# A change to a kernel

A Trainium2 kernel in Tile for eight cores. Each change is traced through the code before it is run; then its result is given, and at the end why.

## The reference

~~~python
import numpy as np
import jax
import jax.numpy as jnp
def _softmax(x, axis=-1):
    return jax.nn.softmax(x, axis=axis)
def _gelu(x):
    return jax.nn.gelu(x, approximate=True)
def _silu(x):
    return jax.nn.silu(x)
def _sigmoid(x):
    return jax.nn.sigmoid(x)
def _layernorm(x, axis=-1, eps=1e-05):
    m = jnp.mean(x, axis=axis, keepdims=True)
    v = jnp.var(x, axis=axis, keepdims=True)
    return (x - m) / jnp.sqrt(v + eps)
def _scatter_add(tgt, idx, src, axis=0):
    return tgt.at[idx].add(src)
def _segment_sum(src, seg, n):
    return jax.ops.segment_sum(src, seg, n)
kernel_name = 'mk_conv_preact_d1_conv_nchw256_r2_d849b3'
def setup_float32(seed: int=0):
    np.random.seed(seed)
    _w = jnp.asarray
    def _rec_inputs():
        import jax
        import jax.numpy as jnp
        _gk = jax.random.key(0)
        x = -0.0002091 + 1 * jax.random.normal(jax.random.fold_in(_gk, 1), (32, 128, 56, 56), jnp.float32)
        return x
    x = _rec_inputs()
    def _L0_conv_setup():
        import jax, jax.numpy as jnp
        import numpy as np
        THRESHOLD = 0.05
        def _quantize(weight, Wp, Wn):
            max_val = jnp.max(jnp.abs(weight))
            safe_max = jnp.where(max_val > 0, max_val, jnp.ones_like(max_val))
            w_norm = jnp.where(max_val > 0, weight / safe_max, weight)
            delta = THRESHOLD * jnp.max(jnp.abs(w_norm))
            tern = jnp.where(w_norm > delta, 1.0, jnp.where(w_norm < -delta, -1.0, 0.0)).astype(weight.dtype)
            wq = jnp.where(tern > 0, Wp[0] * tern, jnp.where(tern < 0, Wn[0] * tern, tern))
            return wq
        key = jax.random.key(0)
        k1, k2, k3 = jax.random.split(key, 3)
        x = jax.random.normal(k1, (32, 128, 56, 56), dtype=jnp.float32)
        weight = jax.random.normal(k2, (128, 128, 3, 3), dtype=jnp.float32) * 0.05
        bias = jax.random.normal(k3, (128,), dtype=jnp.float32) * 0.01
        Wp = jnp.ones((1,), dtype=jnp.float32)
        Wn = jnp.ones((1,), dtype=jnp.float32)
        return {'x': x, 'weight': weight, 'bias': bias, 'Wp': Wp, 'Wn': Wn}
    _L0_conv_all = _L0_conv_setup()
    _L0_conv_in = {k: v for k, v in _L0_conv_all.items() if k in ('weight', 'bias', 'Wp', 'Wn')}
    del _L0_conv_all
    return {'x': x, 'L0_conv_weight': _L0_conv_in['weight'], 'L0_conv_bias': _L0_conv_in['bias'], 'L0_conv_Wp': _L0_conv_in['Wp'], 'L0_conv_Wn': _L0_conv_in['Wn']}
def reference_float32(x, L0_conv_weight, L0_conv_bias, L0_conv_Wp, L0_conv_Wn):
    import jax
    import jax.numpy as jnp
    def _L0_conv_ref(x, weight, bias, Wp, Wn):
        import jax, jax.numpy as jnp
        import numpy as np
        THRESHOLD = 0.05
        def _quantize(weight, Wp, Wn):
            max_val = jnp.max(jnp.abs(weight))
            safe_max = jnp.where(max_val > 0, max_val, jnp.ones_like(max_val))
            w_norm = jnp.where(max_val > 0, weight / safe_max, weight)
            delta = THRESHOLD * jnp.max(jnp.abs(w_norm))
            tern = jnp.where(w_norm > delta, 1.0, jnp.where(w_norm < -delta, -1.0, 0.0)).astype(weight.dtype)
            wq = jnp.where(tern > 0, Wp[0] * tern, jnp.where(tern < 0, Wn[0] * tern, tern))
            return wq
        wq = _quantize(weight, Wp, Wn)
        out = jax.lax.conv_general_dilated(x, wq, window_strides=(1, 1), padding=((1, 1), (1, 1)), lhs_dilation=(1, 1), rhs_dilation=(1, 1), dimension_numbers=('NCHW', 'OIHW', 'NCHW'), feature_group_count=1)
        return out + bias[None, :, None, None]
    def _gn(v, G=32, eps=1e-05):
        B_, C_, H_, W_ = v.shape
        g = v.reshape(B_, G, C_ // G, H_, W_)
        m = jnp.mean(g, axis=(2, 3, 4), keepdims=True)
        s = jnp.var(g, axis=(2, 3, 4), keepdims=True)
        return ((g - m) / jnp.sqrt(s + eps)).reshape(v.shape)
    def _ln_c(v, eps=1e-06):
        m = jnp.mean(v, axis=1, keepdims=True)
        s = jnp.var(v, axis=1, keepdims=True)
        return (v - m) / jnp.sqrt(s + eps)
    def _ln_t(v, eps=1e-05):
        m = jnp.mean(v, axis=-1, keepdims=True)
        s = jnp.var(v, axis=-1, keepdims=True)
        return (v - m) / jnp.sqrt(s + eps)
    def _to_tokens(v):
        B_, C_, H_, W_ = v.shape
        return v.reshape(B_, C_, H_ * W_).transpose(0, 2, 1)
    def _from_tokens(t, like):
        B_, C_, H_, W_ = like.shape
        return t.transpose(0, 2, 1).reshape(B_, C_, H_, W_)
    x = x + _L0_conv_ref(_gn(x), L0_conv_weight, L0_conv_bias, L0_conv_Wp, L0_conv_Wn)
    return x
_drawn_inputs = setup_float32
def setup_float32(seed=0):
    import zlib
    import numpy as np
    out = dict(_drawn_inputs(seed))
    spreads = {}
    factors = {'L0_conv_bias': 174.019}
    for name, (base, spread) in spreads.items():
        noise = np.random.default_rng([zlib.crc32(name.encode()), seed]).standard_normal(out[name].shape)
        drawn = base * np.exp(spread * noise) if base else spread * noise
        out[name] = jnp.asarray(drawn.astype(out[name].dtype))
    for name, factor in factors.items():
        out[name] = (out[name] * factor).astype(out[name].dtype)
    return out
def setup_inputs():
    return {k: jnp.asarray(v).astype(jnp.bfloat16) for k, v in setup_float32(0).items()}
def reference(**inputs):
    out = reference_float32(**{k: v.astype(jnp.float32) for k, v in inputs.items()})
    return jax.tree.map(lambda v: v.astype(jnp.bfloat16), out)
~~~

## The kernel

This version passes the check below.

~~~python
import math
import numpy as np
import concourse.bass as bass
from concourse import mybir
from concourse.masks import make_identity
from concourse.libnrt import ArmIdentity, get_fabric
BF = mybir.dt.bfloat16
F32 = mybir.dt.float32
ACT = mybir.ActivationFunctionType
ALU = mybir.AluOpType
AX = mybir.AxisListType
ET = mybir.EngineType
N_CORES = 8
NS = 4
H = 56
HW = H * H
CH = 8 * H
NCH = HW // CH
PW = H + 2
EPS = 1e-5
THR = float(np.float32(0.05))
ACT_CHUNKS = (0, 4)
DVE_CHUNKS = tuple(c for c in range(NCH) if c not in ACT_CHUNKS)
UNITS = [[(0, 4), (4, 4)] + [(8 * i, 8) for i in range(1, 7)]] + [[(8 * i, 8) for i in range(7)]] * 3
ROUNDS = [(0, r, n) for r, n in UNITS[0]]
ROUNDS += [(1, 0, 16), (1, 16, 16), (1, 32, 24)]
ROUNDS += [(2, 0, 24), (2, 24, 32), (3, 0, 24), (3, 24, 32)]
SLOT = [0, 1, 2, 0]
DUMMY_A, DUMMY_B, DUMMY_C = 8, 8, 8
def input_shard_spec():
    return {"x": (("core_a", "core_b", "hbm"), None, None, None)}
_BY_LOGICAL = {}
def _chip(arm):
    if not _BY_LOGICAL:
        for k in range(128):
            a = ArmIdentity(k, n=128)
            _BY_LOGICAL[a.logical] = a.pa
    base = arm.logical - arm.logical % N_CORES
    return [_BY_LOGICAL[base + r] for r in range(N_CORES)]
def kernel(tc, ins, outs):
    nc = tc.nc
    x, w, bias = ins["x"], ins["L0_conv_weight"], ins["L0_conv_bias"]
    wp, wn = ins["L0_conv_Wp"], ins["L0_conv_Wn"]
    xv = x.rearrange("n c h w -> n c (h w)")
    ov = outs[0].rearrange("(r n) c h w -> n c r (h w)", n=NS)
    fabric = get_fabric()
    with tc.sbuf_pool(name="const", bufs=1) as cp, \
         tc.sbuf_pool(name="work", bufs=2) as wk, \
         tc.psum_pool(name="ps", bufs=5) as pp, \
         tc.psum_pool(name="ps1", bufs=1) as pt:
        xr = cp.tile([128, NS, HW], BF, name="xr")
        recv = cp.tile([128, 3, 7, HW], BF, name="recv")
        wraw = cp.tile([128, 128 * 9], BF, name="wraw")
        wq = cp.tile([128, 9, 128], BF, name="wq")
        wT = cp.tile([128, 9, 128], BF, name="wT")
        wb = cp.tile([128, 9, 128], BF, name="wb")
        wa = cp.tile([128, 9, 128], BF, name="wa")
        ident = cp.tile([128, 128], BF, name="ident")
        gm = cp.tile([128, 128], F32, name="gm")
        gm0 = cp.tile([128, 128], F32, name="gm0")
        biasb = cp.tile([128, 1], BF, name="biasb")
        wpn = cp.tile([128, 2], BF, name="wpn")
        wpnf = cp.tile([128, 2], F32, name="wpnf")
        biasf = cp.tile([128, 1], F32, name="biasf")
        epst = cp.tile([128, 1], F32, name="epst")
        thr2 = cp.tile([128, 2], F32, name="thr2")
        ones1 = cp.tile([1, 128], BF, name="ones1")
        junk = cp.tile([128, CH], BF, name="junk")
        mx = cp.tile([128, 1], BF, name="mx")
        m1 = cp.tile([1, 1], BF, name="m1")
        dpn = cp.tile([128, 2], F32, name="dpn")
        asum = cp.tile([128, len(ACT_CHUNKS), 2], F32, name="asum")
        xns = [cp.tile([128, PW * PW], BF, name=f"xn{i}") for i in range(2)]
        tp = pt.tile([128, 9, 128], BF, name="tp")
        sm = pt.tile([128, 512], F32, name="sm")
        def stats_chunk(st, j, i, c):
            nc.vector.bn_stats(out=st[:, i, :], in_=xr[:, j, c * CH:(c + 1) * CH])
        def stats_act(i):
            c = ACT_CHUNKS[i]
            xc = xr[:, 0, c * CH:(c + 1) * CH]
            nc.scalar.activation(out=junk[:], in_=xc, func=ACT.Identity, scale=1.0 / HW,
                                 accum_out=asum[:, i, 0:1])
            nc.scalar.activation(out=junk[:], in_=xc, func=ACT.Square, scale=1.0 / math.sqrt(HW),
                                 accum_out=asum[:, i, 1:2])
        def moments(j, st, n):
            mv = wk.tile([128, 2], F32, name="mv")
            nc.vector.bn_aggr(out=mv[:], in_=st[:, :n, :].rearrange("p a b -> p (a b)"))
            nc.vector.scalar_tensor_tensor(out=mv[:, 1:2], in0=mv[:, 0:1], scalar=mv[:, 0:1], in1=mv[:, 1:2],
                                           op0=ALU.mult, op1=ALU.add)
            return mv
        def coefs(gp):
            gs = wk.tile([128, 2], F32, name="gs")
            nc.vector.tensor_copy(gs[:], gp)
            ng = wk.tile([128, 4], F32, name="ng")
            nc.vector.scalar_tensor_tensor(out=ng[:, 0:1], in0=gs[:, 0:1], scalar=gs[:, 0:1], in1=gs[:, 1:2],
                                           op0=ALU.mult, op1=ALU.subtract)
            nc.scalar.activation(out=ng[:, 1:2], in_=ng[:, 0:1], func=ACT.Sqrt, bias=epst[:], scale=-1.0)
            nc.vector.reciprocal(out=ng[:, 2:3], in_=ng[:, 1:2])
            return gs, ng
        def nbias(gs, ng):
            nc.vector.scalar_tensor_tensor(out=ng[:, 3:4], in0=gs[:, 0:1], scalar=-1.0, in1=ng[:, 2:3],
                                           op0=ALU.mult, op1=ALU.mult)
        def xview(j):
            return xr[:, j, :].rearrange("p (h w) -> p h w", w=H)
        def pad(j):
            return xns[j % 2][:].rearrange("p (h w) -> p h w", w=PW)
        def norm_act(j, ng, a, b):
            nc.scalar.activation(out=pad(j)[:, 1 + a:1 + b, 1:57], in_=xview(j)[:, a:b, :], func=ACT.Identity,
                                 bias=ng[:, 3:4], scale=ng[:, 2:3])
        def conv(j, r, n):
            ps = pp.tile([128, 8, H], F32, name="cps")
            for k in range(9):
                kh, kw = divmod(k, 3)
                nc.tensor.matmul(ps[:, :n, :], lhsT=wq[:, k, :], rhs=pad(j)[:, r + kh:r + kh + n, kw:kw + H],
                                 start=(k == 0), stop=(k == 8))
            return ps
        def evac(j, r, n, ps):
            xc = xr[:, j, r * H:(r + n) * H]
            nc.vector.scalar_tensor_tensor(out=xc, in0=ps[:, :n, :].rearrange("p a b -> p (a b)"),
                                           scalar=biasf[:], in1=xc, op0=ALU.add, op1=ALU.add)
        def dummy(n):
            for _ in range(n):
                nc.tensor.matmul(sm[:, 256:384], lhsT=ident[:], rhs=ident[:], start=True, stop=True)
        with tc.manual_schedule(engines={ET.PE, ET.DVE, ET.Activation, ET.SP}):
            def ld(eng, a, b):
                eng.dma_start(out=xr[:, 0, a * CH:b * CH], in_=xv[0, :, a * CH:b * CH])
            nc.sync.dma_start(out=wraw[:], in_=w.rearrange("o i a b -> o (i a b)"))
            ld(nc.scalar, 0, 1)
            ld(nc.sync, 1, 3)
            ld(nc.scalar, 3, 5)
            ld(nc.sync, 5, 7)
            with nc.allow_non_contiguous_dma(reason="tiny parameter vectors"):
                nc.sync.dma_start(out=wpn[:, 0:1], in_=wp.rearrange("(c o) -> c o", o=1).to_broadcast([128, 1]))
                nc.sync.dma_start(out=wpn[:, 1:2], in_=wn.rearrange("(c o) -> c o", o=1).to_broadcast([128, 1]))
                nc.sync.dma_start(out=biasb[:], in_=bias.rearrange("(c o) -> c o", o=1))
            for j in range(1, NS):
                nc.sync.dma_start(out=xr[:, j, :], in_=xv[j, :, :])
            make_identity(nc, ident[:])
            nc.vector.memset(epst[:], EPS)
            nc.vector.memset(gm[:], 0.25)
            gv = gm[:].rearrange("p (g u) -> p g u", u=4)
            nc.gpsimd.affine_select(out=gv, in_=gv, pattern=[[-4, 32], [0, 4]], compare_op=ALU.is_ge,
                                    fill=0.0, base=0, channel_multiplier=1)
            nc.gpsimd.affine_select(out=gv, in_=gv, pattern=[[4, 32], [0, 4]], compare_op=ALU.is_ge,
                                    fill=0.0, base=3, channel_multiplier=-1)
            nc.scalar.activation(out=dpn[:, 0:1], in_=epst[:], func=ACT.Sqrt)
            nc.vector.memset(thr2[:, 0:1], THR)
            nc.vector.memset(thr2[:, 1:2], -THR)
            nc.vector.memset(ones1[:], 1.0)
            for t in xns:
                nc.vector.memset(t[:, 0:PW + 1], 0.0)
                nc.vector.memset(t[:, PW * PW - PW - 1:PW * PW], 0.0)
                edge = t[:, 2 * PW - 1:2 * PW - 1 + 56 * PW].rearrange("p (h w) -> p h w", w=PW)
                nc.vector.memset(edge[:, :, 0:2], 0.0)
            nc.vector.tensor_scalar(out=gm0[:], in0=gm[:], scalar1=len(DVE_CHUNKS) / NCH, scalar2=None, op0=ALU.mult)
            wv = wraw[:].rearrange("o (i k) -> o i k", k=9)
            for k in range(9):
                nc.tensor.transpose(tp[:, k, :], wv[:, :, k], ident[:])
            nc.vector.tensor_reduce(out=mx[:], in_=wraw[:], axis=AX.X, op=ALU.max, apply_absolute_value=True)
            st = wk.tile([128, NCH, 6], F32, name="st")
            stats_chunk(st, 0, 0, DVE_CHUNKS[0])
            stats_chunk(st, 0, 1, DVE_CHUNKS[1])
            stats_chunk(st, 0, 2, DVE_CHUNKS[2])
            stats_act(0)
            nc.scalar.copy(wT[:], tp[:])
            stats_chunk(st, 0, 3, DVE_CHUNKS[3])
            dummy(DUMMY_A)
            nc.tensor.matmul(sm[0:1, 0:128], lhsT=mx[:], rhs=ident[:], start=True, stop=True)
            dummy(DUMMY_B)
            nc.vector.reduce_max(out=m1[:], in_=sm[0:1, 0:128], axis=AX.X)
            nc.tensor.matmul(sm[:, 128:129], lhsT=ones1[:], rhs=m1[:], start=True, stop=True)
            dummy(DUMMY_C)
            stats_act(1)
            nc.scalar.copy(wpnf[:], wpn[:])
            nc.scalar.copy(biasf[:], biasb[:])
            for i in range(4, len(DVE_CHUNKS)):
                stats_chunk(st, 0, i, DVE_CHUNKS[i])
            nc.vector.tensor_tensor(out=dpn[:], in0=sm[:, 128:129].to_broadcast([128, 2]), in1=thr2[:], op=ALU.mult)
            mv = moments(0, st, len(DVE_CHUNKS))
            gp = sm[:, 130:132]
            for i in range(len(ACT_CHUNKS)):
                nc.tensor.matmul(gp, lhsT=gm[:], rhs=asum[:, i, :], start=(i == 0), stop=False)
            nc.tensor.matmul(gp, lhsT=gm0[:], rhs=mv[:], start=False, stop=True)
            def quant(a, b):
                nc.vector.tensor_scalar(out=wb[:, a:b, :], in0=wT[:, a:b, :], scalar1=dpn[:, 1:2],
                                        scalar2=wpnf[:, 1:2], op0=ALU.is_lt, op1=ALU.mult)
                nc.vector.tensor_scalar(out=wa[:, a:b, :], in0=wT[:, a:b, :], scalar1=dpn[:, 0:1],
                                        scalar2=wpnf[:, 0:1], op0=ALU.is_gt, op1=ALU.mult)
                nc.vector.tensor_tensor(out=wq[:, a:b, :], in0=wa[:, a:b, :], in1=wb[:, a:b, :], op=ALU.subtract)
            quant(0, 3)
            gs, ng = coefs(gp)
            nc.vector.tensor_scalar(out=pad(0)[:, 1:7, 1:57], in0=xview(0)[:, 0:6, :], scalar1=gs[:, 0:1],
                                    scalar2=ng[:, 2:3], op0=ALU.subtract, op1=ALU.mult)
            nbias(gs, ng)
            quant(3, 9)
            for a, b in [(6, 17), (17, 33), (33, 49), (49, 56)]:
                norm_act(0, ng, a, b)
            for j in range(NS):
                units = UNITS[j]
                todo = list(range(NCH))
                for u, (r, n) in enumerate(units):
                    ps = conv(j, r, n)
                    evac(j, r, n, ps)
                    if j + 1 == NS:
                        continue
                    if u == 0:
                        st = wk.tile([128, NCH, 6], F32, name="st")
                    if u >= len(units) - 7:
                        for c in todo[:2]:
                            stats_chunk(st, j + 1, c, c)
                        todo = todo[2:]
                    if u == len(units) - 4:
                        mv = moments(j + 1, st, NCH)
                    if u == len(units) - 3:
                        gp = sm[:, 132 + 2 * j:134 + 2 * j]
                        nc.tensor.matmul(gp, lhsT=gm[:], rhs=mv[:], start=True, stop=True)
                        gs, ng = coefs(gp)
                        nbias(gs, ng)
                        norm_act(j + 1, ng, 0, 28)
                        norm_act(j + 1, ng, 28, 56)
        groups = [list(range(N_CORES))]
        pid = nc.sync.partition_id()
        half = [(1, 4), (4, 8)]
        def px(r, n):
            return slice(r * H, (r + n) * H)
        for part in range(2):
            rounds = [t for t in ROUNDS if t[0] // 2 == part]
            used = sorted({SLOT[j] for j, _, _ in rounds})
            with tc.collective(replica_groups=groups, sems=2 * len(rounds), alternate_barrier_sems=True,
                               shared_outs=[recv[:, s, :, :] for s in used]) as cc:
                cc.wait_entry_barrier(synchronizes=[])
                for arm in tc.SwitchCoreId([ET.Pool], n=128):
                    rk = arm.logical % N_CORES
                    peers = _chip(arm)
                    root = peers[0]
                    masks = [fabric.get_dma_mask(p.rid, int(p.se_id), root.rid, int(root.se_id)) for p in peers]
                    for k, (j, r, n) in enumerate(rounds):
                        if rk == 0:
                            for h, (lo, hi) in enumerate(half):
                                inc = sum(m.bit_count() for m in masks[lo:hi])
                                cc.wait_inc(cc.sems[2 * k + h], inc,
                                            acquire=[recv[:, SLOT[j], lo - 1:hi - 1, px(r, n)]])
                        else:
                            h = 0 if rk < half[0][1] else 1
                            cc.remote_dma(recv[:, SLOT[j], rk - 1, px(r, n)], xr[:, j, px(r, n)],
                                          remote_sem=cc.sems[2 * k + h], pid=root.pnc, routing_id=root.rid,
                                          dma_engine_mask=masks[rk])
            with tc.manual_schedule(engines={ET.SP}):
                with tc.If(pid == 0):
                    for j, r, n in rounds:
                        nc.sync.dma_start(out=ov[j, :, 0, px(r, n)], in_=xr[:, j, px(r, n)])
                        for lo, hi in half:
                            nc.sync.dma_start(out=ov[j, :, lo:hi, px(r, n)],
                                              in_=recv[:, SLOT[j], lo - 1:hi - 1, px(r, n)])
~~~

## The check

Each version is built for the chip and then run in the instruction-level simulator with its race detector on. The run must end, and the outputs must be finite and agree with the reference within bounds. A version can fail by a data race, a semaphore race, a deadlock, NaN or inf, wrong values, a read of memory that it has not written, or a refusal by the build. The simulator fills memory that was never written with NaN and refuses most reads of bytes that still belong to an earlier tile. Tile gives a tile its slot at its first write; tiles of one tag take their slots in the order in which the code first writes them, while other ready work may be reordered; a deadlock over slots is found when the kernel is built.

## Change 1, to the kernel above

~~~diff
--- before.py
+++ after.py
@@ -19,14 +19,15 @@
 PW = H + 2
 EPS = 1e-5
 THR = float(np.float32(0.05))
-ACT_CHUNKS = (0, 4)
-DVE_CHUNKS = tuple(c for c in range(NCH) if c not in ACT_CHUNKS)
-UNITS = [[(0, 4), (4, 4)] + [(8 * i, 8) for i in range(1, 7)]] + [[(8 * i, 8) for i in range(7)]] * 3
+N_ACT = 4
+N_DVE = NCH - N_ACT
+UNITS = [[(0, 5), (5, 5), (10, 6)] + [(8 * i, 8) for i in range(2, 7)]] + [[(8 * i, 8) for i in range(7)]] * 3
 ROUNDS = [(0, r, n) for r, n in UNITS[0]]
-ROUNDS += [(1, 0, 16), (1, 16, 16), (1, 32, 24)]
-ROUNDS += [(2, 0, 24), (2, 24, 32), (3, 0, 24), (3, 24, 32)]
+ROUNDS += [(j, r, n) for j in (1, 2) for r, n in ((0, 16), (16, 16), (32, 16), (48, 8))]
+ROUNDS += [(3, r, n) for r, n in ((0, 16), (16, 16), (32, 24))]
 SLOT = [0, 1, 2, 0]
-DUMMY_A, DUMMY_B, DUMMY_C = 8, 8, 8
+PART = [0, 0, 0, 1]
+DUMMY_A, DUMMY_B, DUMMY_C = 2, 12, 12
 def input_shard_spec():
     return {"x": (("core_a", "core_b", "hbm"), None, None, None)}
 _BY_LOGICAL = {}
@@ -57,44 +58,49 @@
         wa = cp.tile([128, 9, 128], BF, name="wa")
         ident = cp.tile([128, 128], BF, name="ident")
         gm = cp.tile([128, 128], F32, name="gm")
-        gm0 = cp.tile([128, 128], F32, name="gm0")
+        gmb = cp.tile([128, 128], BF, name="gmb")
+        diag = cp.tile([128, 128], BF, name="diag")
+        onesb = cp.tile([128, 128], BF, name="onesb")
         biasb = cp.tile([128, 1], BF, name="biasb")
         wpn = cp.tile([128, 2], BF, name="wpn")
         wpnf = cp.tile([128, 2], F32, name="wpnf")
         biasf = cp.tile([128, 1], F32, name="biasf")
         epst = cp.tile([128, 1], F32, name="epst")
         thr2 = cp.tile([128, 2], F32, name="thr2")
-        ones1 = cp.tile([1, 128], BF, name="ones1")
-        junk = cp.tile([128, CH], BF, name="junk")
-        mx = cp.tile([128, 1], BF, name="mx")
-        m1 = cp.tile([1, 1], BF, name="m1")
+        junk = cp.tile([128, 2 * CH], BF, name="junk")
+        mx = cp.tile([128, 1], F32, name="mx")
+        mall = cp.tile([128, 1], F32, name="mall")
         dpn = cp.tile([128, 2], F32, name="dpn")
-        asum = cp.tile([128, len(ACT_CHUNKS), 2], F32, name="asum")
+        asum = cp.tile([128, 2, 4], F32, name="asum")
         xns = [cp.tile([128, PW * PW], BF, name=f"xn{i}") for i in range(2)]
         tp = pt.tile([128, 9, 128], BF, name="tp")
         sm = pt.tile([128, 512], F32, name="sm")
+        xs = pp.tile([128, 8, H], F32, name="cps")[:, 0:2, :].rearrange("p a b -> p (a b)")
         def stats_chunk(st, j, i, c):
             nc.vector.bn_stats(out=st[:, i, :], in_=xr[:, j, c * CH:(c + 1) * CH])
-        def stats_act(i):
-            c = ACT_CHUNKS[i]
-            xc = xr[:, 0, c * CH:(c + 1) * CH]
-            nc.scalar.activation(out=junk[:], in_=xc, func=ACT.Identity, scale=1.0 / HW,
-                                 accum_out=asum[:, i, 0:1])
-            nc.scalar.activation(out=junk[:], in_=xc, func=ACT.Square, scale=1.0 / math.sqrt(HW),
-                                 accum_out=asum[:, i, 1:2])
-        def moments(j, st, n):
-            mv = wk.tile([128, 2], F32, name="mv")
-            nc.vector.bn_aggr(out=mv[:], in_=st[:, :n, :].rearrange("p a b -> p (a b)"))
+        def square_act(a, b, col):
+            nc.scalar.activation(out=junk[:, :(b - a) * CH], in_=xr[:, 0, a * CH:b * CH], func=ACT.Square,
+                                 scale=1.0 / math.sqrt(N_DVE * CH), accum_out=asum[:, 1, col:col + 1])
+        def sum_pe(c):
+            q = CH // 4
+            for i in range(4 * c, 4 * c + 4):
+                nc.tensor.matmul(xs, lhsT=gmb[:], rhs=xr[:, 0, i * q:(i + 1) * q], start=(i == 0),
+                                 stop=(i == 4 * N_ACT - 1))
+        def moments(mv, st, n):
+            nc.vector.bn_aggr(out=mv, in_=st[:, :n, :].rearrange("p a b -> p (a b)"))
             nc.vector.scalar_tensor_tensor(out=mv[:, 1:2], in0=mv[:, 0:1], scalar=mv[:, 0:1], in1=mv[:, 1:2],
                                            op0=ALU.mult, op1=ALU.add)
-            return mv
-        def coefs(gp):
+        def coefs(gp, parts, meanwhile=lambda: None):
             gs = wk.tile([128, 2], F32, name="gs")
-            nc.vector.tensor_copy(gs[:], gp)
+            if parts > 1:
+                nc.vector.tensor_reduce(out=gs[:], in_=gp.rearrange("p (a b) -> p a b", b=parts), axis=AX.X, op=ALU.add)
+            else:
+                nc.vector.tensor_copy(gs[:], gp)
             ng = wk.tile([128, 4], F32, name="ng")
             nc.vector.scalar_tensor_tensor(out=ng[:, 0:1], in0=gs[:, 0:1], scalar=gs[:, 0:1], in1=gs[:, 1:2],
                                            op0=ALU.mult, op1=ALU.subtract)
             nc.scalar.activation(out=ng[:, 1:2], in_=ng[:, 0:1], func=ACT.Sqrt, bias=epst[:], scale=-1.0)
+            meanwhile()
             nc.vector.reciprocal(out=ng[:, 2:3], in_=ng[:, 1:2])
             return gs, ng
         def nbias(gs, ng):
@@ -124,21 +130,24 @@
         with tc.manual_schedule(engines={ET.PE, ET.DVE, ET.Activation, ET.SP}):
             def ld(eng, a, b):
                 eng.dma_start(out=xr[:, 0, a * CH:b * CH], in_=xv[0, :, a * CH:b * CH])
+            def col(v):
+                return v.rearrange("(c o) -> c o", o=1)
             nc.sync.dma_start(out=wraw[:], in_=w.rearrange("o i a b -> o (i a b)"))
             ld(nc.scalar, 0, 1)
             ld(nc.sync, 1, 3)
             ld(nc.scalar, 3, 5)
-            ld(nc.sync, 5, 7)
             with nc.allow_non_contiguous_dma(reason="tiny parameter vectors"):
-                nc.sync.dma_start(out=wpn[:, 0:1], in_=wp.rearrange("(c o) -> c o", o=1).to_broadcast([128, 1]))
-                nc.sync.dma_start(out=wpn[:, 1:2], in_=wn.rearrange("(c o) -> c o", o=1).to_broadcast([128, 1]))
-                nc.sync.dma_start(out=biasb[:], in_=bias.rearrange("(c o) -> c o", o=1))
+                nc.sync.dma_start(out=wpn[:, 0:1], in_=col(wp).to_broadcast([128, 1]))
+                nc.sync.dma_start(out=wpn[:, 1:2], in_=col(wn).to_broadcast([128, 1]))
+                ld(nc.sync, 5, 6)
+                ld(nc.scalar, 6, 7)
+                nc.sync.dma_start(out=biasb[:], in_=col(bias))
             for j in range(1, NS):
                 nc.sync.dma_start(out=xr[:, j, :], in_=xv[j, :, :])
             make_identity(nc, ident[:])
             nc.vector.memset(epst[:], EPS)
-            nc.vector.memset(gm[:], 0.25)
-            gv = gm[:].rearrange("p (g u) -> p g u", u=4)
+            nc.vector.memset(gmb[:], 0.25)
+            gv = gmb[:].rearrange("p (g u) -> p g u", u=4)
             nc.gpsimd.affine_select(out=gv, in_=gv, pattern=[[-4, 32], [0, 4]], compare_op=ALU.is_ge,
                                     fill=0.0, base=0, channel_multiplier=1)
             nc.gpsimd.affine_select(out=gv, in_=gv, pattern=[[4, 32], [0, 4]], compare_op=ALU.is_ge,
@@ -146,53 +155,63 @@
             nc.scalar.activation(out=dpn[:, 0:1], in_=epst[:], func=ACT.Sqrt)
             nc.vector.memset(thr2[:, 0:1], THR)
             nc.vector.memset(thr2[:, 1:2], -THR)
-            nc.vector.memset(ones1[:], 1.0)
+            nc.vector.memset(onesb[:], 1.0)
+            nc.vector.memset(asum[:], 0.0)
             for t in xns:
                 nc.vector.memset(t[:, 0:PW + 1], 0.0)
                 nc.vector.memset(t[:, PW * PW - PW - 1:PW * PW], 0.0)
                 edge = t[:, 2 * PW - 1:2 * PW - 1 + 56 * PW].rearrange("p (h w) -> p h w", w=PW)
                 nc.vector.memset(edge[:, :, 0:2], 0.0)
-            nc.vector.tensor_scalar(out=gm0[:], in0=gm[:], scalar1=len(DVE_CHUNKS) / NCH, scalar2=None, op0=ALU.mult)
             wv = wraw[:].rearrange("o (i k) -> o i k", k=9)
             for k in range(9):
                 nc.tensor.transpose(tp[:, k, :], wv[:, :, k], ident[:])
             nc.vector.tensor_reduce(out=mx[:], in_=wraw[:], axis=AX.X, op=ALU.max, apply_absolute_value=True)
+            nc.vector.tensor_scalar(out=diag[:], in0=ident[:], scalar1=mx[:], scalar2=None, op0=ALU.mult)
+            square_act(0, 1, 1)
+            square_act(1, 3, 2)
+            square_act(3, 4, 3)
+            sum_pe(0)
+            sum_pe(1)
+            nc.tensor.matmul(sm[:, 0:128], lhsT=onesb[:], rhs=diag[:], start=True, stop=True)
+            sum_pe(2)
+            sum_pe(3)
+            dummy(DUMMY_B)
+            nc.scalar.activation(out=junk[:, :CH // 4], in_=xs, func=ACT.Identity, scale=1.0 / (N_DVE * CH),
+                                 accum_out=asum[:, 0, 1:2])
+            for a in range(0, 9, 3):
+                nc.scalar.copy(wT[:, a:a + 3, :], tp[:, a:a + 3, :])
+            nc.gpsimd.tensor_copy(out=wpnf[:], in_=wpn[:])
+            nc.scalar.copy(biasf[:], biasb[:])
             st = wk.tile([128, NCH, 6], F32, name="st")
-            stats_chunk(st, 0, 0, DVE_CHUNKS[0])
-            stats_chunk(st, 0, 1, DVE_CHUNKS[1])
-            stats_chunk(st, 0, 2, DVE_CHUNKS[2])
-            stats_act(0)
-            nc.scalar.copy(wT[:], tp[:])
-            stats_chunk(st, 0, 3, DVE_CHUNKS[3])
-            dummy(DUMMY_A)
-            nc.tensor.matmul(sm[0:1, 0:128], lhsT=mx[:], rhs=ident[:], start=True, stop=True)
-            dummy(DUMMY_B)
-            nc.vector.reduce_max(out=m1[:], in_=sm[0:1, 0:128], axis=AX.X)
-            nc.tensor.matmul(sm[:, 128:129], lhsT=ones1[:], rhs=m1[:], start=True, stop=True)
+            nc.vector.tensor_scalar(out=gm[:], in0=gmb[:], scalar1=N_DVE / NCH, scalar2=None, op0=ALU.mult)
+            nc.vector.reduce_max(out=mall[:], in_=sm[:, 0:128], axis=AX.X)
+            nc.vector.tensor_tensor(out=dpn[:], in0=mall[:].to_broadcast([128, 2]), in1=thr2[:], op=ALU.mult)
+            for i in range(N_DVE):
+                stats_chunk(st, 0, i, N_ACT + i)
+            moments(asum[:, :, 0], st, N_DVE)
+            gp = sm[:, 128:136]
+            nc.tensor.matmul(gp, lhsT=gm[:], rhs=asum[:].rearrange("p a b -> p (a b)"), start=True, stop=True)
             dummy(DUMMY_C)
-            stats_act(1)
-            nc.scalar.copy(wpnf[:], wpn[:])
-            nc.scalar.copy(biasf[:], biasb[:])
-            for i in range(4, len(DVE_CHUNKS)):
-                stats_chunk(st, 0, i, DVE_CHUNKS[i])
-            nc.vector.tensor_tensor(out=dpn[:], in0=sm[:, 128:129].to_broadcast([128, 2]), in1=thr2[:], op=ALU.mult)
-            mv = moments(0, st, len(DVE_CHUNKS))
-            gp = sm[:, 130:132]
-            for i in range(len(ACT_CHUNKS)):
-                nc.tensor.matmul(gp, lhsT=gm[:], rhs=asum[:, i, :], start=(i == 0), stop=False)
-            nc.tensor.matmul(gp, lhsT=gm0[:], rhs=mv[:], start=False, stop=True)
-            def quant(a, b):
-                nc.vector.tensor_scalar(out=wb[:, a:b, :], in0=wT[:, a:b, :], scalar1=dpn[:, 1:2],
+            def below(a):
+                nc.gpsimd.tensor_scalar(out=wb[:, a:a + 3, :], in0=wT[:, a:a + 3, :], scalar1=dpn[:, 1:2],
                                         scalar2=wpnf[:, 1:2], op0=ALU.is_lt, op1=ALU.mult)
-                nc.vector.tensor_scalar(out=wa[:, a:b, :], in0=wT[:, a:b, :], scalar1=dpn[:, 0:1],
+            def above(a):
+                nc.vector.tensor_scalar(out=wa[:, a:a + 3, :], in0=wT[:, a:a + 3, :], scalar1=dpn[:, 0:1],
                                         scalar2=wpnf[:, 0:1], op0=ALU.is_gt, op1=ALU.mult)
-                nc.vector.tensor_tensor(out=wq[:, a:b, :], in0=wa[:, a:b, :], in1=wb[:, a:b, :], op=ALU.subtract)
-            quant(0, 3)
-            gs, ng = coefs(gp)
+            def ternary(a):
+                nc.vector.tensor_tensor(out=wq[:, a:a + 3, :], in0=wa[:, a:a + 3, :], in1=wb[:, a:a + 3, :],
+                                        op=ALU.subtract)
+            for a in range(0, 9, 3):
+                below(a)
+            above(0)
+            ternary(0)
+            gs, ng = coefs(gp, 4, lambda: above(3))
             nc.vector.tensor_scalar(out=pad(0)[:, 1:7, 1:57], in0=xview(0)[:, 0:6, :], scalar1=gs[:, 0:1],
                                     scalar2=ng[:, 2:3], op0=ALU.subtract, op1=ALU.mult)
             nbias(gs, ng)
-            quant(3, 9)
+            ternary(3)
+            above(6)
+            ternary(6)
             for a, b in [(6, 17), (17, 33), (33, 49), (49, 56)]:
                 norm_act(0, ng, a, b)
             for j in range(NS):
@@ -210,11 +229,12 @@
                             stats_chunk(st, j + 1, c, c)
                         todo = todo[2:]
                     if u == len(units) - 4:
-                        mv = moments(j + 1, st, NCH)
+                        mv = wk.tile([128, 2], F32, name="mv")
+                        moments(mv[:], st, NCH)
                     if u == len(units) - 3:
-                        gp = sm[:, 132 + 2 * j:134 + 2 * j]
+                        gp = sm[:, 136 + 2 * j:138 + 2 * j]
                         nc.tensor.matmul(gp, lhsT=gm[:], rhs=mv[:], start=True, stop=True)
-                        gs, ng = coefs(gp)
+                        gs, ng = coefs(gp, 1)
                         nbias(gs, ng)
                         norm_act(j + 1, ng, 0, 28)
                         norm_act(j + 1, ng, 28, 56)
@@ -224,7 +244,7 @@
         def px(r, n):
             return slice(r * H, (r + n) * H)
         for part in range(2):
-            rounds = [t for t in ROUNDS if t[0] // 2 == part]
+            rounds = [t for t in ROUNDS if PART[t[0]] == part]
             used = sorted({SLOT[j] for j, _, _ in rounds})
             with tc.collective(replica_groups=groups, sems=2 * len(rounds), alternate_barrier_sems=True,
                                shared_outs=[recv[:, s, :, :] for s in used]) as cc:
@@ -247,8 +267,15 @@
                                           dma_engine_mask=masks[rk])
             with tc.manual_schedule(engines={ET.SP}):
                 with tc.If(pid == 0):
+                    def out_cross(j, r, n):
+                        lo, hi = half[1]
+                        nc.sync.dma_start(out=ov[j, :, lo:hi, px(r, n)], in_=recv[:, SLOT[j], lo - 1:hi - 1, px(r, n)])
+                    late = None
                     for j, r, n in rounds:
+                        lo, hi = half[0]
                         nc.sync.dma_start(out=ov[j, :, 0, px(r, n)], in_=xr[:, j, px(r, n)])
-                        for lo, hi in half:
-                            nc.sync.dma_start(out=ov[j, :, lo:hi, px(r, n)],
-                                              in_=recv[:, SLOT[j], lo - 1:hi - 1, px(r, n)])
+                        nc.sync.dma_start(out=ov[j, :, lo:hi, px(r, n)], in_=recv[:, SLOT[j], lo - 1:hi - 1, px(r, n)])
+                        if late:
+                            out_cross(*late)
+                        late = (j, r, n)
+                    out_cross(*late)
~~~

### Trace

1. Hunks in order.
- Constants: `N_ACT = 4`, `N_DVE = 3`; image 0 units become 5+5+6 rows then five of 8; ROUNDS become 8+4+4 for part 0 and 3 for part 1 through `PART`; dummy counts.
- Tiles: `gm0`, `ones1`, `m1` go; `gmb`, `diag`, `onesb`, `mall` come; `mx` is fp32; `junk` doubles; `asum` is [128, 2, 4]; `xs` is a 112-column view of one "cps" tile.
- Helpers: `square_act`, `sum_pe`; `moments` takes its output; `coefs` takes `parts` and a callback.
- Loads: chunks 5 and 6 split over SP and ACT; parameter loads move.
- Setup: the 0.25 block mask is built in `gmb`; `asum` is zeroed.
- Image 0 statistics: PE sums, ACT squares, DVE chunks 4 to 6; `gm` is now written from `gmb`; one matmul into `sm[:, 128:136]`.
- Quantisation: `below` on Pool, `above` and `ternary` on DVE.
- Image loop: `mv` is allocated there; gp columns move to 136+2j; `coefs(gp, 1)`.
- Tail: 32 and 6 semaphores, and reordered output DMAs.

2. PSUM space. "cps" is 8·56·4 = 1792 B, one bank, five buffers: 5 banks. `tp` is 9·256 = 2304 B, 2 banks. `sm` is one. The total is 8, unchanged, since `xs` takes a "cps" slot.

3. Could `xs` deadlock the slots? Its first write is `sum_pe(0)`, before any `conv`, in the same order as its `pp.tile` call. Its last reader is the ACT Identity, which follows 16 matmuls that need only `gmb` and chunks 0 to 3. ACT ahead of it runs squares of those same chunks. Nothing there waits on a conv, so the slot is freed.

4. Do interleaved groups lose partial sums? `sum_pe` starts at i=0 and stops at i=15 in the `xs` bank. Between `sum_pe(1)` and `sum_pe(2)` comes `sm[:, 0:128]` with start. The Trainium skill's PSUM page says first_mm clears only the 2 KiB bank it writes; `sm` is another bank. Inside `sm`, each matmul starts and stops alone, so a cleared bit costs nothing: data stay.

5. Threshold. `diag` = ident × mx; ones^T·diag puts mx[n] in column n on every partition; `reduce_max` over 128 columns gives the global maximum in `mall`. The values are bf16 weights, so the bf16 `diag` loses nothing. `dpn` is rewritten after the warm-up Sqrt wrote its column 0; Tile tracks that write.

6. Image 0 arithmetic. q = 112; 16 slices cover 1792 columns, chunks 0 to 3. `xs` holds group averages; scale 1/(3·448) = 1/1344 with accumulation gives S/1344 in `asum[:, 0, 1]`. Squares go to `asum[:, 1, 1..3]` from chunks 0, 1-2 and 3, also over 1344. `moments(asum[:, :, 0], st, 3)` puts the mean of chunks 4 to 6 and its second moment in column 0. `asum[:, 0, 2:4]` is covered by the memset.
The matmul uses `scalar1=N_DVE / NCH`, so `gm` = 0.25·3/7. Then S/1344·3/7 = S/3136, and the DVE mean times 3/7 is its share. Averaging the already averaged `xs` sum again leaves it unchanged. `coefs(gp, 4, ...)` sums each four columns. Image 0 statistics are right.

7. Who else reads `gm`? The old text had `nc.vector.memset(gm[:], 0.25)` and a separate `gm0` carrying the fraction. Now the only write to `gm` is `nc.vector.tensor_scalar(out=gm[:], in0=gmb[:], scalar1=N_DVE / NCH, ...)`, so it holds 0.107 within a group. The loop still has `nc.tensor.matmul(gp, lhsT=gm[:], rhs=mv[:], start=True, stop=True)`.
Trip j=0, at u = 5 (8 units, len−3): `mv` came from `moments(mv[:], st, NCH)`, over all 7 chunks, so it is the full mean and full E[x²]. The matmul yields 3/7 of both.
`coefs(gp, 1)` takes the `tensor_copy` branch with no correction. Could a later factor restore 7/3? `ng` is gs0² − gs1; Sqrt with scale −1 and bias EPS; reciprocal. None does.

8. Size of the error. Inputs are near unit variance with small group means. E[x²] near 1 becomes 0.429, so rstd is about sqrt(7/3) = 1.53 rather than 1. `norm_act` writes images 1, 2 and 3 at 1.53 times the reference. The convolution sums 1152 ternary products, with a spread of tens, and its scale error dominates x and bias. Three of every four images are 53 % off in that term. The argument of the Sqrt stays positive, so nothing becomes NaN.

9. Quantisation operands. `below` on Pool reads `wT`, `dpn` and `wpnf`, all SBUF, and writes SBUF, so Pool touches no PSUM. `wpnf` is written by Pool from `wpn` first; `wT` slices come from ACT copies. `ternary(a)` waits for both halves. `above(3)` inside `coefs` precedes `ternary(3)`. Each of the nine slices is written before image 0's conv.

10. First conv trip. Unit (0,5) reads pad rows 0 to 6; the DVE line writes rows 1 to 6 (x rows 0 to 5), and row 0 was zeroed. Unit (5,5) reads rows 5 to 11, inside norm_act rows 7 to 17. The last unit reaches row 57, zeroed. Eight units give seven statistics slots for seven chunks, two per slot, done by u=4, where `moments` runs after the chunk calls in the same trip.

11. Rounds. Image 0's units cover 56 rows, images 1 and 2 do 16+16+16+8, image 3 does 16+16+24. Part 0 uses slots 0, 1, 2; part 1 reuses slot 0. Its `shared_outs` names that slot, and the entry barrier stands before the sends; how the builder fences it is not printed. `late` emits each far half once, the final call included. `sems=2 * len(rounds)` is 32 in part 0 and 6 in part 1, and the wait increments come from the same masks as before.

12. Weighing. No printed line shows a deadlock, an unwritten read or an illegal operand. The one certain fault, on every schedule, is step 7: `gm` lost its plain 0.25 meaning while the loop for images 1 to 3 still uses it with full moments. The forecast is a run that ends with finite outputs that miss the reference.

Verdict before the run: it gives wrong values (chance of passing: 4 in 100).

### Result

The version gave wrong values.

~~~text
AssertionError: relative error 4.558498e-01 > 2e-2
assert 0.45584977797163667 < 0.02
~~~

## Trying a fix

Step 7 found this fault. The message's 0.45584977797163667, against the bound 0.02, fits its factor: an excess of sqrt(7/3) − 1 = 0.528 on images 1 to 3, three of four, gives about 0.528·sqrt(3/4) = 0.457. The loop needs an unscaled fp32 mask in `gm`.

~~~diff
--- before.py
+++ after.py
@@ -59,4 +59,5 @@
         ident = cp.tile([128, 128], BF, name="ident")
         gm = cp.tile([128, 128], F32, name="gm")
+        gm0 = cp.tile([128, 128], F32, name="gm0")
         gmb = cp.tile([128, 128], BF, name="gmb")
         diag = cp.tile([128, 128], BF, name="diag")
@@ -184,5 +185,5 @@
             nc.scalar.copy(biasf[:], biasb[:])
             st = wk.tile([128, NCH, 6], F32, name="st")
-            nc.vector.tensor_scalar(out=gm[:], in0=gmb[:], scalar1=N_DVE / NCH, scalar2=None, op0=ALU.mult)
+            nc.vector.tensor_scalar(out=gm0[:], in0=gmb[:], scalar1=N_DVE / NCH, scalar2=None, op0=ALU.mult)
             nc.vector.reduce_max(out=mall[:], in_=sm[:, 0:128], axis=AX.X)
             nc.vector.tensor_tensor(out=dpn[:], in0=mall[:].to_broadcast([128, 2]), in1=thr2[:], op=ALU.mult)
@@ -191,5 +192,5 @@
             moments(asum[:, :, 0], st, N_DVE)
             gp = sm[:, 128:136]
-            nc.tensor.matmul(gp, lhsT=gm[:], rhs=asum[:].rearrange("p a b -> p (a b)"), start=True, stop=True)
+            nc.tensor.matmul(gp, lhsT=gm0[:], rhs=asum[:].rearrange("p a b -> p (a b)"), start=True, stop=True)
             dummy(DUMMY_C)
             def below(a):
@@ -213,4 +214,5 @@
             above(6)
             ternary(6)
+            nc.vector.tensor_copy(gm[:], gmb[:])
             for a, b in [(6, 17), (17, 33), (33, 49), (49, 56)]:
                 norm_act(0, ng, a, b)
~~~

Image 0 keeps its 3/7 through `gm0`, and images 1 to 3 average full moments with an exact 0.25 in `gm`, written before the image loop. The new tile takes 512 B per partition; the large tiles `xr` and `recv` take 156800 B, and the rest leaves room below the usable 208 KiB. The copy adds no PSUM use. The measured error is explained by the scale alone, so a hidden second fault is unlikely. Chance of passing: 95 in 100.

The patched version passed the check.

The patched version passed, which confirms the cause; it was not run on a chip. The patch cures the fault: `gm0` carries the fraction for image 0, and `gm` is the plain mask again. It adds 512 B per partition and one DVE copy, and gives up no part of the change. Another place would be `gs` for image 0, scaled by `N_DVE / NCH` after its `tensor_reduce`, with `gm` left plain. That other form was not run.

## Why change 1 failed

The rule comes from the code and the reference: a matrix that averages full moments must hold 1/4 for each of the four channels of a group. A fraction belongs only in the matrix whose operand was divided by a smaller count. Before the change, `nc.vector.memset(gm[:], 0.25)` and a separate `gm0` kept the two apart. A chip would compute the same wrong numbers.

The trace in hindsight. The forecast was right. Step 7 decided it, by asking who else reads `gm`, and step 8's factor fits the reported error. The message also supports step 6's claim that image 0 is right: with all four images off, the same estimate would give about 0.53. The pass of the patched version, which leaves image 0's arithmetic as it was, bears this out.

One false step, 10: "Unit (5,5) reads rows 5 to 11, inside norm_act rows 7 to 17". Rows 5 and 6 lie outside that range; the DVE `tensor_scalar` into `pad(0)[:, 1:7, 1:57]` writes them. The coverage still holds.

Step 11 left the fencing of slot 0 to lines not printed, and said so.

To carry over. When a change folds a scale into a constant tile that several matmuls share, list every later reader of that tile and check that each operand expects the scale.
